# A change to a kernel

A Trainium2 kernel in raw Bass. Each change is traced through the code before it is run; then its result is given, and at the end why.

## The inputs

The reference program's inputs, by name, type and shape:

~~~text
x: float32 [6250, 256]
src: int32 [106250]
dst: int32 [106250]
edge_type_11: int32 [106250]
L0_gnn_weight: float32 [256, 256]
L0_gnn_bias: float32 [256]
L0_gnn_alpha: float32 [11, 1]
L0_mix_Wqkv: float32 [256, 768]
L0_mix_Wout: float32 [256, 256]
L0_mix_gamma: float32 [256]
L0_ffn_sW1: float32 [256, 256]
L0_ffn_sb1: float32 [256]
L0_ffn_sW2: float32 [256, 128]
L0_ffn_sb2: float32 [128]
L0_ffn_sW3: float32 [128, 256]
L0_ffn_sb3: float32 [256]
L0_ffn_eW1: float32 [4, 256, 128]
L0_ffn_eb1: float32 [4, 128]
L0_ffn_eW2: float32 [4, 128, 64]
L0_ffn_eb2: float32 [4, 64]
L0_ffn_eW3: float32 [4, 64, 256]
L0_ffn_eb3: float32 [4, 256]
L0_ffn_gW: float32 [256, 4]
L0_ffn_gb: float32 [4]
~~~

## The kernel

This version passes the check below. Parts that the changes do not touch are left out, as marked.

~~~python
from contextlib import ExitStack
import concourse.bass as bass
from concourse import mybir
F32 = mybir.dt.float32
I32 = mybir.dt.int32
ALU = mybir.AluOpType
ACT = mybir.ActivationFunctionType
AX = mybir.AxisListType
P = 128
EPS = 1e-5
HEADS = 8
COL_SHIFT, ROW_SHIFT, ID_BITS, REL_MASK = 4, 17, 13, 15
ID_MASK = (1 << ID_BITS) - 1
BIAS = 1 << 30
PAD_ROW = 8000
class Tally:
    def __init__(self, eng, sem):
        self.eng, self.sem, self.count, self.marks = eng, sem, 0, 0
    def mark(self, ins):
        ins.then_inc(self.sem, 1)
        self.count = self.count + 1
        self.marks += 1
    def settle(self):
        self.eng.wait_ge(self.sem, self.count)
class FinalUnits:
    def __init__(self, eng, unit_rows, units):
        self.eng = eng
        self.unit_rows, self.units = unit_rows, units
        self.begun = eng.alloc_register(f"units_begun_{eng.engine.name}")
        eng.reg_mov(self.begun, 0)
    def next(self):
        return self.eng.snap(self.begun, min_val=0, max_val=self.units - 1)
    def left(self):
        return self.eng.If(self.eng.snap(self.begun, min_val=0, max_val=self.units) < self.units)
    def run_left(self, unit):
        steps = 5
        with self.eng.Fori(0, self.units // steps):
            with self.left():
                with self.eng.Fori(0, steps):
                    with self.left():
                        unit(self.next())
    def begin(self):
        self.eng.reg_add(self.begun, self.begun, 1)
    def due(self, info):
        n = self.eng.snap(self.begun, min_val=0, max_val=self.units)
        return self.eng.If(n * self.unit_rows + (self.unit_rows - 1) < info[0])
def load_info(nc, eng, body_info, i, rows, count):
    _, vals = nc.values_load_multi_w_load_instructions(
        body_info[:].rearrange("o b c -> o (b c)")[0:1, bass.ds(i * 4, count)], engines=[eng.engine], min_val=0,
        max_val=rows - 1,
        skip_runtime_bounds_check_because="clamped to the last node when unpacked, and rows are not negative")
    return vals
def either(eng, tallies, case, one, other):
    at = [(t.count, t.marks) for t in tallies]
    with eng.If(case):
        one()
    ends = [t.marks for t in tallies]
    for t, (count, marks) in zip(tallies, at):
        t.count, t.marks = count, marks
    with eng.Else():
        other()
    assert ends == [t.marks for t in tallies]
def repeat(eng, tally, body, first, end):
    start = tally.count
    body(first, False)
    per = tally.count - start
    with eng.Fori(first + 1, end) as i:
        if per:
            tally.count = i * per + (start - first * per)
        body(i, True)
    tally.count = start + per * (end - first)
def program(nc, x, src, dst, edge_type, gnn_w, gnn_b, alpha, wqkv, wout, gamma,
            sw1, sb1, sw2, sb2, sw3, sb3, ew1, eb1, ew2, eb2, ew3, eb3, gw, gb, out):
    N, D = x.shape
    E = src.shape[0]
    R = alpha.shape[0]
    K2 = D // P
    U = 125
    UNITS = N // U
    PAIRS = UNITS // 2
    DH = D // HEADS
    SCALE = float(DH) ** -0.5
    NE, EH1, EH2 = ew1.shape[0], ew1.shape[2], ew2.shape[2]
    assert N % (2 * U) == 0 and D == 256 and E % U == 0 and N < PAD_ROW < 1 << ID_BITS
    ECOLS = E // U
    NCOLS = N // U
    MSGS = 2 * E + N
    BITS = (MSGS - 1).bit_length()
    COLS = (1 << BITS) // P
    BLOCKS = COLS // P
    TILES = -(-MSGS // P)
    RING = 16
    HALF = RING // 2
    WINDOW = 64
    PAIR_ACC = 2
    BODIES = -(-TILES // RING)
    HALF_ACC = RING + 1
    BODY_ACC = 2 * HALF_ACC
    TILE_END = BODIES * RING + 1
    WCOLS = -(-BODIES * RING // (PAIRS + 1))
    assert RING <= WCOLS and WCOLS * (PAIRS + 1) <= COLS
    WIDE = -(-(N + P) // D) * D
    CHUNK = 10
    CHUNKS = UNITS // CHUNK
    GROUP = CHUNK // 2
    assert UNITS % CHUNK == 0 and UNITS * D <= K2 * WIDE and 4 * PAIRS < BODIES
    GT0 = D + U
    with ExitStack() as ctx:
        def sb(name, shape, dt=F32):
            return ctx.enter_context(nc.sbuf_tensor(name, shape, dt))
        def sem(name):
            return ctx.enter_context(nc.semaphore(name))
        ctx.enter_context(nc.allow_non_contiguous_dma(reason="bias columns of a few hundred elements"))
        xn_dram = nc.dram_tensor("xn_dram", (N, D), F32).ap()
        xnt_dram = nc.dram_tensor("xnt_dram", (P, UNITS, K2 * U), F32).ap()
        xb_dram = nc.dram_tensor("xb_dram", (N, D), F32).ap()
        base_dram = nc.dram_tensor("base_dram", (N, D), F32).ap()
        bank = [ctx.enter_context(nc.psum_tensor(f"bank{i}", [P, 512], F32)) for i in range(8)]
        wqkv_s = sb("wqkv_s", [P, K2, 3 * D])
        wout_s = sb("wout_s", [P, K2, D])
        gnnw_s = sb("gnnw_s", [P, K2, D])
        sw1_s = sb("sw1_s", [P, K2, D])
        sw2_s = sb("sw2_s", [P, K2, P])
        sw3_s = sb("sw3_s", [P, D])
        ew1_s = sb("ew1_s", [P, K2, NE, EH1])
        ew2_s = sb("ew2_s", [P, NE, EH2])
        ew3_s = sb("ew3_s", [P, NE // 2, D])
        gw_s = sb("gw_s", [P, K2, NE])
        sb1_s = sb("sb1_s", [P, K2])
        sb2_s = sb("sb2_s", [P, 1])
        eb1_s = sb("eb1_s", [P, NE])
        eb2_s = sb("eb2_s", [P, NE // 2])
        b5_s = sb("b5_s", [NE + 1, D])
        gamma_b = sb("gamma_b", [P, D])
        gnnb_b = sb("gnnb_b", [P, D])
        gb_b = sb("gb_b", [P, NE])
        alpha_b = sb("alpha_b", [P, R])
        ident = sb("ident", [P, P])
        ones = sb("ones", [P, P])
        zeros = sb("zeros", [1, P])
        iota_p = sb("iota_p", [P, 1], I32)
        bit_i = sb("bit_i", [P, 7], I32)
        sign = sb("sign", [P, 7])
        before = sb("before", [P, NE, NE])
        expert_i = sb("expert_i", [NE, 2, 2, EH2], I32)
        spread = sb("spread", [NE, NE // 2, P])
        carrier = sb("carrier", [P, 1])
        newton = sb("newton", [P, 2])
        mdif = sb("mdif", [P, 2])
        half_pow = sb("half_pow", [P, 1])
        nodes = sb("nodes", [P, WIDE])
        xin = sb("xin", [P, 2, D])
        xnt = sb("xnt", [P, 2, K2, U])
        t0 = sb("t0", [P, 2, D])
        t1 = sb("t1", [P, 2, D])
        t2 = sb("t2", [P, 2, D])
        stats = sb("stats", [P, 2, 6])
# ... lines 158 to 172 left out
        e2g = sb("e2g", [P, 2, NE // 2, U])
        g5 = sb("g5", [P, 2, NE + 1])
        g5t = sb("g5t", [NE + 1, 2, U])
        gs = sb("gs", [P, 2, 8, NE])
        gsq = sb("gsq", [P, 2, 3, NE, NE])
# ... lines 178 to 226 left out
        q_q, q_sub, q_exp, q_norm, q_tr, q_trc, q_o, q_var, q_rstd, q_ln, q_base = (sem(n) for n in (
            "q_q", "q_shifted", "q_exp", "q_softmax", "q_transposed", "q_t", "q_mix", "q_var", "q_rstd",
            "q_layernorm", "q_base"))
# ... lines 230 to 235 left out
        f_keep, f_gate_order = sem("f_residual_kept"), sem("f_gate_order")
        f_p, f_pe, f_g, f_gt, f_gtc, f_gb, f_e2g, f_o, f_res = (sem(n) for n in (
            "f_gates", "f_gatesexp", "f_weights", "f_weights_turned", "f_weights_t", "f_spread", "f_gated",
            "f_out", "f_result"))
        turns, at_, plain = [], 0, [[(512 * q, 512 * q + 512, 1.0)] for q in range(4)]
        for k in range(8, BITS + 1):
# ... lines 242 to 246 left out
            elif k < BITS:
                signs = [[(P * c, P * c + P, -1.0 if c >> (k - 14) & 1 else 1.0) for c in range(4 * q, 4 * q + 4)]
                         for q in range(4)]
            else:
                signs = plain
            turns.append((at_, signs))
# ... lines 253 to 255 left out
        NW = 20
        @block.sync
        def _(sp):
# ... lines 259 to 290 left out
            def rows_of(u):
                return u * U if isinstance(u, int) else sp.snap(u * U)
            t = Tally(sp, s_order["sp"])
            def p1(c, warm):
                at = c * CHUNK if not warm else sp.snap(c * CHUNK)
                at5 = c * CHUNK + GROUP if not warm else sp.snap(c * CHUNK + GROUP)
                for g, a in ((0, at), (1, at5)):
                    sp.wait_ge(n_trc, c * CHUNK + GROUP * (g + 1))
                    sp.dma_start(xnt_dram[:, bass.ds(a, GROUP), :],
                                 xnt_ring[:, GROUP * g:GROUP * g + GROUP].rearrange("p m k n -> p m (k n)")
                                 ).then_inc(n_tstore[g], 16)
                sp.wait_ge(n_xn, c * CHUNK + CHUNK)
                sp.dma_start(xn_dram.rearrange("(u p) d -> p u d", p=U)[:, bass.ds(at, CHUNK), :],
                             x_all[0:U, bass.ds(at, CHUNK), :]).then_inc(n_store, 16)
            repeat(sp, t, p1, 0, CHUNKS)
            def xb(b, warm):
                at = [rows_of(2 * b + s) for s in range(2)]
                for s in range(2):
                    if warm:
                        sp.wait_ge(b_sum, 2 * b + s - 1)
                    sp.dma_start(xin[0:U, s], x[bass.ds(at[s], U), :]).then_inc(b_ld[s], 16)
                for s in range(2):
                    sp.wait_ge(b_sum, 2 * b + s + 1)
                    sp.dma_start(xb_dram[bass.ds(at[s], U), :], t2[0:U, s]).then_inc(b_st[s], 16)
# ... lines 315 to 318 left out
            def load_xnt(b, freed, count):
                at = 2 * b if isinstance(b, int) else sp.snap(2 * b)
                if count is not None:
                    sp.wait_ge(freed, count)
                sp.dma_start(xnt[:].rearrange("p s k n -> p s (k n)"),
                             xnt_dram[:, bass.ds(at, 2), :]).then_inc(s_tl, 16)
            def p2(b, warm):
                load_xnt(b, c_kv, 2 * b if warm else None)
            repeat(sp, t, p2, 0, PAIRS)
            def load_x(b):
                at = [rows_of(2 * b + s) for s in range(2)]
                for s in range(2):
                    sp.dma_start(xin[0:U, s], xb_dram[bass.ds(at[s], U), :]).then_inc(s_xl[s], 16)
            def store_base(b):
                at = [rows_of(2 * b + s) for s in range(2)]
                for s in range(2):
                    sp.wait_ge(q_base, 2 * b + s + 1)
                    sp.dma_start(base_dram[bass.ds(at[s], U), :], t2[0:U, s]).then_inc(s_stored[s], 16)
# ... lines 337 to 340 left out
            def p3(b, warm):
                if not isinstance(b, int) or b < PAIRS - 1:
                    load_xnt(b + 1, q_q, 2 * b + 2)
                store_base(b - 2)
                load_x(b - 1)
# ... lines 346 to 354 left out
            def load_base(n):
                at = sp.snap(n * U)
                sp.wait_ge(q_base, n + UNITS)
                sp.dma_start(xin[0:U, 0], base_dram[bass.ds(at, U), :]).then_inc(s_xl[0], 16)
                final.begin()
# ... lines 360 to 366 left out
        def _(pool):
            t = Tally(pool, s_pl)
            t.mark(pool.memset(ident[:], 0.0))
            t.mark(pool.memset(ones[:], 1.0))
            t.mark(pool.memset(half_pow[:], -0.5))
            pool.memset(zeros[:], 0.0).then_inc(s_const, 1)
            t.mark(pool.memset(g5[:], 1.0))
            t.mark(pool.memset(before[:], 1.0))
            t.settle()
            pool.affine_select(out=ident[:], in_=ident[:], compare_op=ALU.not_equal, fill=1.0, base=0,
                               pattern=[[-1, P]], channel_multiplier=1).then_inc(s_const, 1)
            pool.affine_select(out=before[:], in_=before[:], compare_op=ALU.is_gt, fill=0.0, base=0,
# ... lines 379 to 388 left out
            def xb(b, warm):
                for s in range(2):
                    if warm:
                        pool.wait_ge(b_st[s], 16 * b)
                    pool.wait_ge(b_ld[s], 16 * b + 16)
                    pool.tensor_tensor(t2[0:U, s], xin[0:U, s], gnnb_b[0:U], ALU.add).then_inc(b_sum, 1)
# ... lines 395 to 401 left out
            def gathers(i, warm):
                for j in range(RING):
                    if j % HALF == 0:
                        t.settle()
                        pool.wait_ge(g_idx, 2 * i + j // HALF + 1)
                        t.mark(pool.tensor_tensor(carrier[0:1], half_pow[0:1], half_pow[0:1], ALU.add))
                    pool.indirect_dma_start(gath[:, j], None, xn_dram[:, :],
                                            bass.IndirectOffsetOnAxis(ap=cols[:, j:j + 1], axis=0)).then_inc(g_in[j], 16)
            repeat(pool, t, gathers, 0, BODIES)
        @block.scalar
        def _(act):
# ... lines 413 to 415 left out
            def p1(c, warm):
                for m in range(CHUNK + 1):
                    u = c * CHUNK + m
                    if m < CHUNK:
                        act.wait_ge(n_xn, u + 1)
                        if warm or m >= 2:
                            act.wait_ge(n_tr, u - 1)
                        act.copy(t0[0:U, m % 2], x_all[0:U, bass.ds(u, 1), :].rearrange("p a d -> p (a d)")
                                 ).then_inc(n_cp, 1)
                    if m >= 1:
                        act.wait_ge(n_tr, u)
                        if warm and m == 1:
                            act.wait_ge(n_tstore[0], 16 * c)
                            act.wait_ge(n_kt, c * CHUNK)
                        if warm and m == GROUP + 1:
                            act.wait_ge(n_tstore[1], 16 * c)
                        act.copy(xnt_ring[:, m - 1], bank[(m - 1) % 2][:, 0:K2 * U].rearrange("p (k n) -> p k n", k=K2)
                                 ).then_inc(n_trc, 1)
            repeat(act, t, p1, 0, CHUNKS)
            act.wait_ge(m_row, 1)
            act.copy(nkrow[:], bank[2][0:1, 0:D].rearrange("p (k n) -> p k n", k=K2)).then_inc(m_rowc, 1)
            for n, (to, signs) in enumerate(turns):
                for q in (1, 3):
                    act.wait_ge(s_turn, 4 * n + q + 1)
                    for lo, hi, sc in signs[q]:
                        last = act.activation((sort_a, sort_b)[to][:, lo:hi], bank[q][:, lo - 512 * q:hi - 512 * q],
                                              ACT.Copy, scale=sc)
                    last.then_inc(s_eva, 1)
            def p2(b, warm):
                for s in range(2):
                    u = 2 * b + s
                    act.wait_ge(c_kv, u + 1)
                    if warm:
                        act.wait_ge(c_ctx, u - 1)
                    act.activation(t0[0:U, s], bank[4 + s][0:U, 0:D], ACT.Exp).then_inc(c_exp, 1)
                    act.copy(t1[0:U, s], bank[4 + s][0:U, D:2 * D]).then_inc(c_v, 1)
            repeat(act, t, p2, 0, PAIRS)
            def p3(b, warm):
                for s in range(2):
                    u = 2 * b + s
                    act.wait_ge(q_sub, u + 1)
                    if warm:
                        act.wait_ge(q_tr, u - 1)
                    for h in range(HEADS):
                        last = act.activation(t0[0:U, s, h * DH:(h + 1) * DH], bank[2 + s][0:U, h * DH:(h + 1) * DH],
                                              ACT.Exp, bias=head[0:U, s, 2, h:h + 1])
                    last.then_inc(q_exp, 1)
                for s in range(2):
                    u = 2 * b + s
                    act.wait_ge(q_tr, u + 1)
                    if warm:
                        act.wait_ge(q_o, u - 1)
                    act.copy(h1t[:, s], bank[4 + s][:, 0:K2 * U].rearrange("p (k n) -> p k n", k=K2)).then_inc(q_trc, 1)
            repeat(act, t, p3, 0, PAIRS)
            final = FinalUnits(act, U, UNITS)
            def weights_out(n):
                act.wait_ge(f_gt, n)
                act.copy(g5t[:, 0], bank[4][0:NE + 1, GT0:GT0 + U]).then_inc(f_gtc, 1)
            def result_out(n):
                at = n * U - U if isinstance(n, int) else act.snap(nc.s_assert_within(n * U - U, 0, N - U))
                act.wait_ge(f_res, n)
                act.dma_start(out[bass.ds(at, U), :], t2[0:U, 0]).then_inc(s_stored[0], 16)
            def gate_part(n):
                act.wait_ge(f_zn, n)
                act.copy(t1[0:U, 1], t1[0:U, 0]).then_inc(f_keep, 1)
                act.wait_ge(f_gl, n)
                act.activation(gs[0:U, 0, 1], gs[0:U, 0, 0], ACT.Exp).then_inc(f_ge, 1)
                act.wait_ge(f_p, n)
                act.activation(gs[0:U, 0, 4], gs[0:U, 0, 3], ACT.Exp).then_inc(f_pe, 1)
                act.wait_ge(f_h, n)
                for k in range(K2):
                    act.activation(h1t[:, 0, k], bank[5][:, k * U:k * U + U], ACT.Relu, bias=sb1_s[:, k:k + 1])
                for e in range(NE):
                    last = act.activation(e1t[:, 0, e], bank[6][:, e * U:e * U + U], ACT.Relu, bias=eb1_s[:, e:e + 1])
                last.then_inc(f_relu, 1)
                weights_out(n)
                act.wait_ge(f_2, n)
                act.activation(h2t[:, 0], bank[5][:, D:D + U], ACT.Relu, bias=sb2_s[:, 0:1]).then_inc(f_h2, 1)
            def unit(acc, n):
                act.wait_ge(g_acc, acc)
                act.copy(xnt[:, 0], agg[:, :, bass.ds(n * U, U)]).then_inc(f_ag, 1)
                with act.If(n > 0):
                    gate_part(n)
                act.wait_ge(f_tr, n + 1)
                act.copy(t3t[:, 0], bank[4][:, D:D + K2 * U].rearrange("p (k n) -> p k n", k=K2)).then_inc(f_znt, 1)
                with act.If(n > 0):
                    result_out(n)
                final.begin()
            for s in range(2):
                act.wait_ge(s_stored[s], 16 * PAIRS)
            with act.Fori(2 * PAIRS, BODIES) as i:
                with final.due(load_info(nc, act, body_info, i, N, 1)):
                    n = final.next()
                    unit(BODY_ACC * i - HALF_ACC, n)
            final.run_left(lambda n: unit(BODY_ACC * BODIES, n))
            gate_part(UNITS)
            result_out(UNITS)
        @block.vector
        def _(dve):
            t = Tally(dve, s_v)
            def do(ins):
                t.mark(ins)
                t.settle()
            V = nc.vector
            dve.wait_ge(s_const, 6)
            for b in range(7):
                t.mark(V.tensor_scalar(bit_i[:, b:b + 1], iota_p[:], b, 1, ALU.logical_shift_right, ALU.bitwise_and))
            t.mark(V.memset(kmax[:], -3.0e38))
# ... lines 524 to 529 left out
            A, B = sort_a, sort_b
# ... lines 531 to 547 left out
            def compare(j, k, negated=False, ready=False):
# ... lines 549 to 553 left out
                def pick(y, x0, x1, op):
                    todo.append((y, x0, x1, op))
# ... lines 556 to 558 left out
                for part in parts_of:
# ... lines 560 to 567 left out
                    for d in range(2):
                        for lo in range(2):
                            op = ALU.min if lo == d else ALU.max
                            mid = 0 if m == 1 else slice(0, m)
                            pick(vo[:, :, d, mid, lo], va[:, :, d, mid, 0], va[:, :, d, mid, 1], op)
                for n, (y, x0, x1, op) in enumerate(todo):
                    if negated:
                        ins = V.scalar_tensor_tensor(y, x1, -1.0, x0, ALU.mult, op)
                    else:
                        ins = V.tensor_tensor(y, x0, x1, op)
                    if ready and n + 1 in (len(todo) // 2, len(todo)):
                        ins.then_inc(s_key, 1)
                        nready += 1
                        if n + 1 == len(todo):
                            dve.wait_ge(s_key, nready)
                    else:
                        t.mark(ins)
                t.settle()
                at = 1 - at
            nturn = 0
            def turn():
                nonlocal at, nturn
                signs = turns[nturn][1]
                for q in (0, 2):
                    dve.wait_ge(s_turn, 4 * nturn + q + 1)
                    for lo, hi, sc in signs[q]:
                        t.mark(V.tensor_scalar(buf[1 - at][:, lo:hi], bank[q][:, lo - 512 * q:hi - 512 * q], sc, None,
                                               ALU.mult))
                t.settle()
                nturn += 1
                dve.wait_ge(s_eva, 2 * nturn)
                at = 1 - at
            for k in range(1, 8):
                for j in range(k - 1, -1, -1):
                    compare(j, k if k < 7 else None, ready=(k == 7 and j == 0))
            for c in range(CHUNKS):
                dve.wait_ge(s_x[c], 16)
# ... lines 605 to 621 left out
            KLAG = 4
            def p1(c, warm):
                for m in range(CHUNK + KLAG):
                    u = c * CHUNK + m
                    if m < CHUNK:
                        xu = x_all[0:U, bass.ds(u, 1)].rearrange("p a d -> p (a d)")
                        V.tensor_scalar(xu, xu, mean_all[0:U, bass.ds(u, 1)], rstd_all[0:U, bass.ds(u, 1)],
                                        ALU.subtract, ALU.mult).then_inc(n_xn, 1)
                    if m >= KLAG:
                        dve.wait_ge(n_kt, u - KLAG + 1)
                        dve.wait_ge(n_kmax, u - KLAG)
                        V.tensor_tensor(kmax[:], bank[3 + (m - KLAG) % 5][:, 0:K2 * U].rearrange("p (k n) -> p k n", k=K2),
                                        kmax[:], ALU.max).then_inc(n_kmax, 1)
# ... lines 635 to 638 left out
            for k in range(8, BITS + 1):
                turn()
                for j in range(k - 1, 6, -1):
                    compare(j - 7, None if k == BITS else k - 7, negated=(j == k - 1), ready=(j == 7))
                turn()
                for j in range(6, -1, -1):
# ... lines 645 to 647 left out
            S, T = buf[at], buf[1 - at]
# ... lines 649 to 659 left out
            for c in range(3):
                b0 = 1 if c == 0 else 0
                t.mark(V.tensor_copy(body_info[:, b0:BODIES, c],
                                     half_row[:, 2 * b0 + c - 1:2 * BODIES + c - 2:2]))
# ... lines 664 to 669 left out
            def weights(at):
                t.settle()
                for r in range(R):
                    t.mark(V.tensor_scalar(parts[:, r], Ti[:, bass.ds(at, WCOLS)], float(r), alpha_b[:, r:r + 1],
                                           ALU.is_equal, ALU.mult))
                t.settle()
                t.mark(V.tensor_reduce(wgt[:, bass.ds(at, WCOLS)], parts[:].rearrange("p r c -> p c r"), AX.X, ALU.add))
            def unpack_cols(tile0, j0):
                V.tensor_scalar(cols[:, j0:j0 + HALF], Si[:, bass.ds(tile0, HALF)], COL_SHIFT, ID_MASK,
                                ALU.logical_shift_right, ALU.bitwise_and).then_inc(g_idx, 1)
# ... lines 680 to 683 left out
            def rows_from(table, at, count):
                _, vals = nc.values_load_multi_w_load_instructions(
                    table[0:1, bass.ds(at, count)], engines=[dve.engine], min_val=0, max_val=N - 1,
                    skip_runtime_bounds_check_because="clamped to the last node when unpacked, and rows are not negative")
                return vals
            def one_hot(i, j, r0, width):
                tile = RING * i + j
                V.tensor_scalar(hot[:, j, 0:width], nodes[:, bass.ds(r0, width)], row_f[:, bass.ds(tile, 1)],
                                wgt[:, bass.ds(tile, 1)], ALU.is_equal, ALU.mult).then_inc(g_hot, 1)
            def add_window(b, r0, width):
                window = agg[:, :, bass.ds(r0, width)]
                return V.tensor_tensor(window, bank[b][:, 0:K2 * width].rearrange("p (k n) -> p k n", k=K2), window,
                                       ALU.add)
            def accumulate_half(i, half, r0):
                dve.wait_ge(g_mm, RING * i + HALF * (half + 1))
                if half or not isinstance(i, int) or i > 0:
                    dve.wait_ge(g_acc, BODY_ACC * i + HALF_ACC * half)
                add_window(half, r0, WINDOW).then_inc(g_acc, HALF_ACC)
            def narrow_body(i, started, beside, rows):
                for j in range(RING):
                    if j == PAIR_ACC and started:
                        accumulate_half(i - 1, 1, rows[0])
                        unpack_cols(RING * i + HALF, HALF)
                    if j == HALF + PAIR_ACC:
                        accumulate_half(i, 0, rows[1])
                        unpack_cols(RING * i + RING, 0)
                    one_hot(i, j, rows[2] if j >= HALF else rows[1], WINDOW)
                    if j in beside:
                        beside[j]()
# ... lines 713 to 730 left out
            def gather_body(i, started, beside, tallies, info=None):
                info = info or load_info(nc, dve, body_info, i, N, 4)
                either(dve, tallies, info[3] < 1, lambda: narrow_body(i, started, beside, info),
                       lambda: wide_body(i, started, beside, info))
            repeat(dve, t, lambda i, warm: gather_body(i, warm, {12: lambda: weights(WCOLS * i + WCOLS)}, [t]), 0,
                   PAIRS)
            dve.wait_ge(c_end, K2)
# ... lines 738 to 749 left out
            def moments(t, units):
                def do(ins):
                    t.mark(ins)
                    t.settle()
                for q, unit in enumerate(units):
                    t.mark(V.bn_stats(stats[0:U, q], unit))
                t.settle()
                w = len(units)
                st = stats[0:U, 0:w]
                mean, var, dif = mv[0:U, 0:w, 0], mv[0:U, 0:w, 1], mdif[0:U, 0:w]
                t.mark(V.tensor_tensor(mean, st[:, :, 1], st[:, :, 4], ALU.add))
                t.mark(V.tensor_tensor(dif, st[:, :, 1], st[:, :, 4], ALU.subtract))
                do(V.tensor_tensor(var, st[:, :, 2], st[:, :, 5], ALU.add))
                t.mark(V.tensor_scalar(mean, mean, 0.5, None, ALU.mult))
                t.mark(V.tensor_scalar(var, var, 1.0 / D, EPS, ALU.mult, ALU.add))
                do(V.scalar_tensor_tensor(dif, dif, 0.25, dif, ALU.mult, ALU.mult))
                do(V.tensor_tensor(var, var, dif, ALU.add))
                y, a = rstd[0:U, 0:w, 0], newton[0:U, 0:w]
                do(V.tensor_scalar(y.bitcast(I32), var.bitcast(I32), 1, None, ALU.logical_shift_right))
                do(V.tensor_scalar(y.bitcast(I32), y.bitcast(I32), -1.0, float(0x5F3759DF), ALU.mult, ALU.add))
                for _ in range(3):
                    do(V.tensor_tensor(a, y, y, ALU.mult))
                    do(V.scalar_tensor_tensor(a, a, -0.5, var, ALU.mult, ALU.mult))
                    do(V.scalar_tensor_tensor(y, a, 1.5, y, ALU.add, ALU.mult))
            def mix_norm(b):
                for s in range(2):
                    dve.wait_ge(q_o, 2 * b + s + 1)
                moments(t, [bank[6][0:U, 0:D], bank[7][0:U, 0:D]])
                for s in range(2):
                    V.scalar_tensor_tensor(t1[0:U, s], bank[6 + s][0:U, 0:D], mv[0:U, s, 0:1], gamma_b[0:U],
                                           ALU.subtract, ALU.mult).then_inc(q_ln, 1)
                dve.wait_ge(q_ln, 2 * b + 2)
                for s in range(2):
                    dve.wait_ge(s_xl[s], 16 * b + 16)
                    dve.wait_ge(s_stored[s], 16 * b)
                    V.scalar_tensor_tensor(t2[0:U, s], t1[0:U, s], rstd[0:U, s], xin[0:U, s], ALU.mult,
                                           ALU.add).then_inc(q_base, 1)
            def p3_steps(b, warm):
                def heads_max():
                    for s in range(2):
                        q = bank[2 + s][0:U, 0:D].rearrange("p (h d) -> p h d", h=HEADS)
                        dve.wait_ge(q_q, 2 * b + s + 1)
                        t.mark(V.tensor_reduce(head[0:U, s, 0], q, AX.X, ALU.max))
                    t.settle()
                    for s in range(2):
                        V.tensor_scalar(head[0:U, s, 2], head[0:U, s, 0], -1.0, None, ALU.mult).then_inc(q_sub, 1)
                def heads_scale():
                    for s in range(2):
                        e = t0[0:U, s].rearrange("p (h d) -> p h d", h=HEADS)
                        dve.wait_ge(q_exp, 2 * b + s + 1)
                        do(V.tensor_reduce(head[0:U, s, 0], e, AX.X, ALU.add))
                        do(V.reciprocal(head[0:U, s, 1], head[0:U, s, 0]))
                        V.tensor_tensor(e, e, head[0:U, s, 1].unsqueeze(2).to_broadcast([U, HEADS, DH]),
                                        ALU.mult).then_inc(q_norm, 1)
                steps = {9: heads_max, 15: heads_scale}
                if warm:
                    steps[3] = lambda: mix_norm(b - 2)
                return steps
            gather_body(PAIRS, True, p3_steps(0, False), [t])
            gather_body(PAIRS + 1, True, p3_steps(1, False), [t])
            repeat(dve, t, lambda i, warm: gather_body(i, True, p3_steps(i - PAIRS, True), [t]), PAIRS + 2, 2 * PAIRS)
            mix_norm(PAIRS - 2)
            mix_norm(PAIRS - 1)
            final = FinalUnits(dve, U, UNITS)
            f = Tally(dve, f_order)
            V.memset(carrier[64:65], 0.0).then_inc(f_keep, 1)
            HEAD_STEPS, GATE_STEPS = 19, 12
            fg = Tally(dve, f_gate_order)
            V.memset(carrier[96:97], 0.0).then_inc(f_gate_order, GATE_STEPS)
            def experts(n):
                dve.wait_ge(f_2, n)
                for q in range(NE // 2):
                    last = V.tensor_scalar(e2t[:, 0, q], bank[7][:, q * U:q * U + U], eb2_s[:, q:q + 1], 0.0,
                                           ALU.add, ALU.max)
                last.then_inc(f_e2, 1)
                dve.wait_ge(f_e2, n)
                dve.wait_ge(f_gb, n)
                V.tensor_tensor(e2g[:, 0], e2t[:, 0], bank[3][:, 0:2 * U].rearrange("p (q n) -> p q n", q=2),
                                ALU.mult).then_inc(f_e2g, 1)
            def result(n):
                dve.wait_ge(f_o, n)
                dve.wait_ge(f_keep, n + 1)
                dve.wait_ge(s_stored[0], n * 16 + (16 * PAIRS - 16))
                V.tensor_tensor(t2[0:U, 0], bank[2][0:U, D:2 * D], t1[0:U, 1], ALU.add).then_inc(f_res, 1)
            def residual(n):
                assert f.marks % HEAD_STEPS == 0
                f.count = n * HEAD_STEPS
                dve.wait_ge(f_keep, n + 1)
                dve.wait_ge(f_y, n + 1)
                dve.wait_ge(s_xl[0], n * 16 + (16 * PAIRS + 16))
                V.tensor_tensor(t1[0:U, 0], bank[4][0:U, 0:D], xin[0:U, 0], ALU.add).then_inc(q_base, 1)
                dve.wait_ge(q_base, n + (UNITS + 1))
                moments(f, [t1[0:U, 0]])
                V.tensor_scalar(t0[0:U, 0], t1[0:U, 0], mv[0:U, 0, 0:1], rstd[0:U, 0], ALU.subtract,
                                ALU.mult).then_inc(f_zn, 1)
            def gates(n):
                def do(ins):
                    fg.mark(ins)
                    fg.settle()
                assert fg.marks % GATE_STEPS == 0
                fg.count = n * GATE_STEPS
                g = gs[0:U, 0]
                h = head[0:U, 0, 0]
                dve.wait_ge(f_log, n)
                do(V.tensor_tensor(g[:, 0], bank[3][0:U, D:D + NE], gb_b[0:U], ALU.add))
                do(V.tensor_reduce(h[:, 0:1], g[:, 0], AX.X, ALU.max))
                V.tensor_scalar(g[:, 0], g[:, 0], h[:, 0:1], None, ALU.subtract).then_inc(f_gl, 1)
                dve.wait_ge(f_ge, n)
                do(V.tensor_reduce(h[:, 0:1], g[:, 1], AX.X, ALU.add))
                do(V.reciprocal(h[:, 1:2], h[:, 0:1]))
                V.tensor_scalar(g[:, 3], g[:, 1], h[:, 1:2], None, ALU.mult).then_inc(f_p, 1)
                dve.wait_ge(f_p, n)
                mine = g[:, 3].unsqueeze(2).to_broadcast([U, NE, NE])
                other = g[:, 3].unsqueeze(1).to_broadcast([U, NE, NE])
                sq = gsq[0:U, 0]
                fg.mark(V.tensor_tensor(sq[:, 0], other, mine, ALU.is_gt))
                do(V.tensor_tensor(sq[:, 1], other, mine, ALU.is_equal))
                do(V.tensor_tensor(sq[:, 1], sq[:, 1], before[0:U], ALU.mult))
                do(V.tensor_tensor(sq[:, 2], sq[:, 1], sq[:, 0], ALU.add))
                do(V.tensor_reduce(g[:, 5], sq[:, 2], AX.X, ALU.add))
                dve.wait_ge(f_pe, n)
                do(V.scalar_tensor_tensor(g[:, 6], g[:, 5], 1.5, g[:, 4], ALU.is_lt, ALU.mult))
                do(V.tensor_reduce(h[:, 2:3], g[:, 6], AX.X, ALU.add))
                do(V.reciprocal(h[:, 3:4], h[:, 2:3]))
                V.tensor_scalar(g5[0:U, 0, 0:NE], g[:, 6], h[:, 3:4], None, ALU.mult).then_inc(f_g, 1)
            def after_first(n, step):
                def run():
                    with dve.If(n > 0):
                        step(n)
                return run
            def unit_steps(n):
                return {4: after_first(n, gates), 8: after_first(n, experts), 9: lambda: residual(n),
                        10: after_first(n, result)}
            with dve.Fori(2 * PAIRS, BODIES) as i:
                info = load_info(nc, dve, body_info, i, N, 4)
                with final.due(info):
                    n = final.next()
                    gather_body(i, True, unit_steps(n), [f, fg], info)
                    final.begin()
                with dve.Else():
                    gather_body(i, True, {}, [], info)
            accumulate_half(BODIES - 1, 1, rows_from(half_row, 2 * BODIES - 1, 1)[0])
            def rest(n):
                steps = unit_steps(n)
                for j in sorted(steps):
                    steps[j]()
                final.begin()
            final.run_left(rest)
            gates(UNITS)
            experts(UNITS)
            result(UNITS)
        @block.tensor
        def _(pe):
            M = nc.tensor.matmul
            pe.wait_ge(s_const, 7)
            pe.wait_ge(s_w, 16 * (NW + 1))
            def turn_unit(src_ap, s, to, o, done):
                for k in range(K2):
                    last = pe.transpose(to[:, o + k * U:o + k * U + U], src_ap[:, k * P:(k + 1) * P], ident[0:U, 0:U])
                last.then_inc(done, 1)
            t = Tally(pe, s_order["pe"])
            def p1(c, warm):
                for m in range(CHUNK + 1):
                    u = c * CHUNK + m
                    if m < CHUNK:
                        pe.wait_ge(n_cp, u + 1)
                        if warm or m >= 2:
                            pe.wait_ge(n_trc, u - 1)
                        turn_unit(t0[0:U, m % 2], 0, bank[m % 2], 0, n_tr)
                    if m >= 1:
                        pe.wait_ge(n_trc, u)
                        if warm or m >= 6:
                            pe.wait_ge(n_kmax, u - 5)
                        for f in range(K2):
                            for k in range(K2):
                                last = M(bank[3 + (m - 1) % 5][:, f * U:f * U + U],
                                         wqkv_s[:, k, D + f * P:D + f * P + P], xnt_ring[:, m - 1, k],
                                         start=(k == 0), stop=(k == K2 - 1))
                        last.then_inc(n_kt, 1)
            repeat(pe, t, p1, 0, CHUNKS)
            pe.wait_ge(m_neg, 1)
            for k in range(K2):
                last = pe.transpose(bank[2][0:1, k * P:(k + 1) * P], nkmax[:, k:k + 1], ident[:])
            last.then_inc(m_row, 1)
            pe.wait_ge(m_rowc, 1)
            for n, (to, _) in enumerate(turns):
                for q in range(4):
                    if q % 2 == 0:
                        pe.wait_ge(s_key, 2 * n + q // 2 + 1)
                    for c in range(4 * q, 4 * q + 4):
                        last = pe.transpose(bank[q][:, (c - 4 * q) * P:(c - 4 * q + 1) * P],
                                            (sort_a, sort_b)[1 - to][:, c * P:(c + 1) * P], ident[:])
                    last.then_inc(s_turn, 1)
            def narrow_body(i, started, beside):
# ... lines 944 to 977 left out
            def sums(i, started, beside, info=None):
                info = info or load_info(nc, pe, body_info, i, N, 4)
                either(pe, [], info[3] < 1, lambda: narrow_body(i, started, beside),
                       lambda: wide_body(i, started, beside))
            def p2_steps(b, warm):
                def kv():
# ... lines 984 to 990 left out
                              stop=(k == K2 - 1))
                        for k in range(K2):
                            M(bank[4 + s][0:U, 0:D], xnt[:, s, k], wqkv_s[:, k, D:2 * D], start=(k == 0), stop=False)
                        M(bank[4 + s][0:U, 0:D], ones[0:1, 0:U], nkrow[:].rearrange("p k n -> p (k n)"), start=False,
                          stop=True).then_inc(c_kv, 1)
                def context():
                    for s in range(2):
                        u = 2 * b + s
                        pe.wait_ge(c_exp, u + 1)
                        pe.wait_ge(c_v, u + 1)
                        for k in range(K2):
                            M(bank[6 + k][:, 0:D], t1[0:U, s, k * P:(k + 1) * P], t0[0:U, s],
                              start=not warm and s == 0, stop=False, skip_group_check=True)
                            last = M(bank[6 + k][:, D:D + 1], t0[0:U, s, k * P:(k + 1) * P], ones[0:U, 0:1],
                                     start=False, stop=False, skip_group_check=True)
                        last.then_inc(c_ctx, 1)
                return {1: kv, 9: context}
            pe.wait_ge(g_idx, 2)
            repeat(pe, t, lambda i, warm: sums(i, warm, p2_steps(i, warm)), 0, PAIRS)
            for k in range(K2):
                M(bank[6 + k][:, 0:D], zeros[:], b5_s[0:1], start=False, stop=True, skip_group_check=True)
                M(bank[6 + k][:, D:D + 1], zeros[:], ones[0:1, 0:1], start=False, stop=True,
                  skip_group_check=True).then_inc(c_end, 1)
            pe.wait_ge(w_ctx, 1)
            pe.wait_ge(s_constv, 1)
            for k in range(K2):
                last = M(bank[4][:, k * D:k * D + D], ctx_t[:, k], wout_s[:, k], start=True, stop=True)
            last.then_inc(w_mm, 1)
            pe.wait_ge(w_done, K2)
            def p3_steps(b, warm):
                def query():
                    pe.wait_ge(s_tl, 16 * (PAIRS + 1) + 16 * b)
                    for s in range(2):
                        if warm:
                            pe.wait_ge(q_exp, 2 * b + s - 1)
                        for k in range(K2):
                            last = M(bank[2 + s][0:U, 0:D], xnt[:, s, k], wqkv_s[:, k, 0:D], start=(k == 0),
                                     stop=(k == K2 - 1))
                        last.then_inc(q_q, 1)
                def turn_query():
                    for s in range(2):
                        pe.wait_ge(q_norm, 2 * b + s - 1)
                        turn_unit(t0[0:U, s], s, bank[4 + s], 0, q_tr)
                def mix():
                    for s in range(2):
                        pe.wait_ge(q_trc, 2 * b + s - 1)
                        for k in range(K2):
                            last = M(bank[6 + s][0:U, 0:D], h1t[:, s, k], mix_w[:, k], start=(k == 0),
                                     stop=(k == K2 - 1))
                        last.then_inc(q_o, 1)
                return {0: query, 2: turn_query, 10: mix} if warm else {0: query}
            repeat(pe, t, lambda i, warm: sums(i, True, p3_steps(i - PAIRS, warm)), PAIRS, 2 * PAIRS)
            last_steps = p3_steps(PAIRS, True)
            last_steps[2]()
            pe.wait_ge(q_ln, 2 * PAIRS - 2)
            last_steps[10]()
            final = FinalUnits(pe, U, UNITS)
            def turn_weights(n):
                pe.wait_ge(f_g, n)
                pe.transpose(bank[4][0:NE + 1, GT0:GT0 + U], g5[0:U, 0], ident[0:U, 0:U]).then_inc(f_gt, 1)
            def spread_weights(n):
                pe.wait_ge(f_gtc, n)
                for q in range(NE // 2):
                    last = M(bank[3][:, q * U:q * U + U], spread[:, q], g5t[0:NE, 0], start=True, stop=True)
                last.then_inc(f_gb, 1)
            def mlp_out(n):
                pe.wait_ge(f_h2, n)
                pe.wait_ge(f_e2g, n)
                M(bank[2][0:U, D:2 * D], h2t[:, 0], sw3_s[:], start=True, stop=False)
                M(bank[2][0:U, D:2 * D], g5t[:, 0], b5_s[:], start=False, stop=False)
                for q in range(NE // 2):
                    last = M(bank[2][0:U, D:2 * D], e2g[:, 0, q], ew3_s[:, q], start=False, stop=(q == 1))
                last.then_inc(f_o, 1)
            def graph_out(n):
                pe.wait_ge(f_ag, n + 1)
                for k in range(K2):
                    last = M(bank[4][0:U, 0:D], xnt[:, 0, k], gnnw_s[:, k], start=(k == 0), stop=(k == K2 - 1))
                last.then_inc(f_y, 1)
            def turn_z(n):
                pe.wait_ge(f_zn, n + 1)
                turn_unit(t0[0:U, 0], 0, bank[4], D, f_tr)
            def first_layers(n):
                pe.wait_ge(f_znt, n + 1)
                for k in range(K2):
                    last = M(bank[3][0:U, D:D + NE], t3t[:, 0, k], gw_s[:, k], start=(k == 0), stop=(k == K2 - 1))
                last.then_inc(f_log, 1)
                for p in range(K2):
                    for k in range(K2):
                        M(bank[5][:, p * U:p * U + U], sw1_s[:, k, p * P:p * P + P], t3t[:, 0, k],
                          start=(k == 0), stop=(k == K2 - 1))
                for e in range(NE):
                    for k in range(K2):
                        last = M(bank[6][:, e * U:e * U + U], ew1_s[:, k, e], t3t[:, 0, k], start=(k == 0),
                                 stop=(k == K2 - 1))
                last.then_inc(f_h, 1)
            def second_layers(n):
                pe.wait_ge(f_relu, n)
                for k in range(K2):
                    M(bank[5][:, D:D + U], sw2_s[:, k], h1t[:, 0, k], start=(k == 0), stop=(k == K2 - 1))
                for e in range(NE):
                    p0 = EH2 * (e % 2)
                    last = M(bank[7][p0:p0 + EH2, (e // 2) * U:(e // 2) * U + U], ew2_s[:, e], e1t[:, 0, e],
                             start=True, stop=True)
                last.then_inc(f_2, 1)
            def after_first(n, step):
                def run():
                    with pe.If(n > 0):
                        step(n)
                return run
            def unit_steps(n):
                return {0: lambda: graph_out(n), 4: after_first(n, turn_weights), 5: after_first(n, second_layers),
                        7: after_first(n, spread_weights), 9: after_first(n, mlp_out), 10: lambda: turn_z(n),
                        RING: lambda: first_layers(n)}
            with pe.Fori(2 * PAIRS, BODIES) as i:
                info = load_info(nc, pe, body_info, i, N, 4)
                with final.due(info):
                    n = final.next()
                    sums(i, True, unit_steps(n), info)
                    final.begin()
                with pe.Else():
                    sums(i, True, {}, info)
            def rest(n):
                steps = unit_steps(n)
                for j in sorted(steps):
                    steps[j]()
                final.begin()
            final.run_left(rest)
            second_layers(UNITS)
            turn_weights(UNITS)
            spread_weights(UNITS)
            mlp_out(UNITS)
_INS = ["x", "src", "dst", "edge_type_11", "L0_gnn_weight", "L0_gnn_bias", "L0_gnn_alpha", "L0_mix_Wqkv",
        "L0_mix_Wout", "L0_mix_gamma", "L0_ffn_sW1", "L0_ffn_sb1", "L0_ffn_sW2", "L0_ffn_sb2", "L0_ffn_sW3",
        "L0_ffn_sb3", "L0_ffn_eW1", "L0_ffn_eb1", "L0_ffn_eW2", "L0_ffn_eb2", "L0_ffn_eW3", "L0_ffn_eb3",
        "L0_ffn_gW", "L0_ffn_gb"]
def kernel(**inputs):
    import numpy as _np
    import concourse.bacc as _bacc
    from concourse import mybir as _mybir
    from concourse.bass_utils import run_bass_kernel_spmd as _run
    nc = _bacc.Bacc("TRN2", target_bir_lowering=False, num_devices=1)
    arrays, args = {}, []
    for name in _INS:
        a = _np.ascontiguousarray(inputs[name])
        arrays[f"in_{name}_dram"] = a
        args.append(nc.dram_tensor(f"in_{name}_dram", a.shape, _mybir.dt.from_np(a.dtype), kind="ExternalInput").ap())
    shape = inputs["x"].shape
    args.append(nc.dram_tensor("out_0_dram", shape, _mybir.dt.float32, kind="ExternalOutput").ap())
    program(nc, *args)
    r = _run(nc, [arrays], core_ids=[0])
    return r.results[0]["out_0_dram"]
~~~

## The check

Each version is built for the chip and then run in the instruction-level simulator with its race detector on. The run must end, and the outputs must be finite and agree with the reference within bounds. A version can fail by a data race, a semaphore race, a deadlock, NaN or inf, wrong values, a read of memory that it has not written, or a refusal by the build. The simulator fills memory that was never written with NaN and refuses most reads of bytes that still belong to an earlier tile.

## Change 1, to the kernel above

~~~diff
--- before.py
+++ after.py
@@ -801,9 +801,9 @@
                         do(V.reciprocal(head[0:U, s, 1], head[0:U, s, 0]))
                         V.tensor_tensor(e, e, head[0:U, s, 1].unsqueeze(2).to_broadcast([U, HEADS, DH]),
                                         ALU.mult).then_inc(q_norm, 1)
-                steps = {9: heads_max, 15: heads_scale}
+                steps = {6: heads_max, 15: heads_scale}
                 if warm:
-                    steps[3] = lambda: mix_norm(b - 2)
+                    steps[9] = lambda: mix_norm(b - 2)
                 return steps
             gather_body(PAIRS, True, p3_steps(0, False), [t])
             gather_body(PAIRS + 1, True, p3_steps(1, False), [t])
@@ -878,8 +878,8 @@
                         step(n)
                 return run
             def unit_steps(n):
-                return {4: after_first(n, gates), 8: after_first(n, experts), 9: lambda: residual(n),
-                        10: after_first(n, result)}
+                return {4: after_first(n, gates), 8: lambda: residual(n), 9: after_first(n, experts),
+                        15: after_first(n, result)}
             with dve.Fori(2 * PAIRS, BODIES) as i:
                 info = load_info(nc, dve, body_info, i, N, 4)
                 with final.due(info):
@@ -1038,12 +1038,12 @@
                             last = M(bank[6 + s][0:U, 0:D], h1t[:, s, k], mix_w[:, k], start=(k == 0),
                                      stop=(k == K2 - 1))
                         last.then_inc(q_o, 1)
-                return {0: query, 2: turn_query, 10: mix} if warm else {0: query}
+                return {0: query, 2: turn_query, 11: mix} if warm else {0: query}
             repeat(pe, t, lambda i, warm: sums(i, True, p3_steps(i - PAIRS, warm)), PAIRS, 2 * PAIRS)
             last_steps = p3_steps(PAIRS, True)
             last_steps[2]()
             pe.wait_ge(q_ln, 2 * PAIRS - 2)
-            last_steps[10]()
+            last_steps[11]()
             final = FinalUnits(pe, U, UNITS)
             def turn_weights(n):
                 pe.wait_ge(f_g, n)
@@ -1099,7 +1099,7 @@
                 return run
             def unit_steps(n):
                 return {0: lambda: graph_out(n), 4: after_first(n, turn_weights), 5: after_first(n, second_layers),
-                        7: after_first(n, spread_weights), 9: after_first(n, mlp_out), 10: lambda: turn_z(n),
+                        7: after_first(n, spread_weights), 9: lambda: turn_z(n), 10: after_first(n, mlp_out),
                         RING: lambda: first_layers(n)}
             with pe.Fori(2 * PAIRS, BODIES) as i:
                 info = load_info(nc, pe, body_info, i, N, 4)
~~~

### Trace

1. Hunks in order.
 - DVE `p3_steps`: `heads_max` moves from step 9 to 6 (banks 2, 3, `head`, `q_sub`). `mix_norm(b - 2)` moves from 3 to 9 (banks 6, 7, t1, t2, xin, `q_ln`, `q_base`).
 - DVE final `unit_steps`: `residual` moves from 9 to 8 (bank 4, t1, t0, `f_zn`). `experts` moves from 8 to 9 (banks 7, 3, e2t, e2g). `result` moves from 10 to 15 (bank 2, t2).
 - PE `p3_steps`: `mix` moves from 10 to 11 (banks 6, 7, `q_o`), and `last_steps[10]` becomes `last_steps[11]`.
 - PE final `unit_steps`: `turn_z` now runs at 9 (bank 4) and `mlp_out` at 10 (bank 2).

2. Does the early `heads_max` starve? It waits `q_q, 2 * b + s + 1`, which `query` gives at PE step 0 of the same body. `query(b)` waits `q_exp, 2 * b + s - 1`: for b=2, s=0 that is 3, and `heads_scale` of body 1 already waited for 4. Its `s_tl` load is issued by SP iteration b-1. That iteration follows `store_base(b-4)` of iteration b-2, whose `q_base` comes from DVE body b-2. Nothing there needs DVE step 7 of body b. `head[.., 2]` is rewritten after `heads_scale` of b-1 waited `q_exp`, so ACT's bias reads are over.

3. Can `mix` overwrite banks 6, 7 before `mix_norm` has read them? `mix` waits only `q_trc`, so the order rests on `g_hot`. On DVE, `narrow_body` runs `one_hot(j)` and then `beside[j]()`. `mix_norm(b-2)` at step 9 contains `dve.wait_ge(q_ln, 2 * b + 2)` after its bank reads, so `one_hot(10)` follows those reads. PE's `mix` at 11 follows the tile-10 matmul if that matmul waits for its hot tile. PE's `narrow_body` and both wide bodies are left out, so the exact `g_hot` lines are not visible. First trip: b=2 reads pair 0, while PE body 2 writes pair 1. Last: the tail's `pe.wait_ge(q_ln, 2 * PAIRS - 2)` matches `mix_norm(PAIRS - 2)`, and key 11 exists for b=PAIRS. No fault is printed here.

4. Does `mix_norm` at 9 block SP or itself? For b=2 it needs `q_o` at 2 (PE body 1, step 11), `s_xl` at 16 (`load_x(0)`) and `s_stored` at 0. For a middle b it needs `s_stored` at 16·(b-2), from `store_base(b-3)` in SP iteration b-1. All of these lie earlier. The marks on `t` per warm body are unchanged in number, so `repeat` still counts correctly.

5. Does the later `result(n)` lose t1[1]? It reads `t1[0:U, 1]` at step 15. The next write is ACT's `act.copy(t1[0:U, 1], t1[0:U, 0])` in `gate_part(n+1)`. ACT first passes `result_out(n)` with `act.wait_ge(f_res, n)`, so the copy comes after the read. That line closes it.

6. Is bank 2 reused too soon? `mlp_out(n+1)` waits `f_h2, n+1`. ACT gives that in `gate_part(n+1)`, again behind `f_res >= n`. Closed.

7. With `experts` now behind `residual`, is bank 3 still read before `first_layers(n)` writes its columns from D? Earlier the chain ran `experts`, `f_zn`, `f_tr`, `f_znt`. Now `mlp_out(n)` at PE step 10 waits `f_e2g, n`, the increment of the very instruction that reads bank 3, and `first_layers` comes at step RING=16. Bank 7 is covered by the same wait.

8. Does the new final order deadlock? At n=1, DVE runs gates(1), residual(1), experts(1), result(1). Residual needs `f_keep` 2, given by ACT's first copy in `gate_part(1)`, and `f_y` 2, given at PE step 0. Experts needs `f_2` and `f_gb` from PE steps 5 and 7. Result needs `f_o` from PE step 10, whose inputs `f_h2` and `f_e2g` precede it. PE's `turn_z` at 9 needs `f_zn` 2 from DVE step 8. No cycle appears.

9. What did `residual` inherit from running after `experts`? It reads `bank[4][0:U, 0:D]`. Among the other users of bank 4 in the same unit are:
 - PE step 4, `pe.transpose(bank[4][0:NE + 1, GT0:GT0 + U], ...)`, after `f_g >= n`;
 - ACT, `act.copy(g5t[:, 0], bank[4][0:NE + 1, GT0:GT0 + U])`, after `f_gt >= n`, which gives `f_gtc`.

 With D=256 and U=125, GT0=381. The columns 381..505 and 0..255 are disjoint, but both lie in one 2 KiB bank of 512 fp32, and both include partitions 0..31. Before, `experts(n)` waited `f_gb >= n`. `spread_weights` gives that after `f_gtc`, so both accesses were complete before `residual`. That wait now comes after `residual`.

10. Do the remaining waits of `residual` order it? `f_keep, n + 1` is raised at the start of `gate_part(n)`, before ACT's exponentials. `f_y, n + 1` is raised by `graph_out` at PE step 0, before `turn_weights` at 4. `s_xl[0]` follows the previous `q_base` through SP. None is at or after `f_gt` or `f_gtc`.

 Could DVE's steps 5 to 8 supply an order? Printed, these are `one_hot` calls without waits. The `g_mm` wait at j=2 concerns body i-1, and the next is at j=10, after step 8. In the other direction, turn_weights needs only `f_g`, which gates(n) raises before residual begins, so it need not wait for residual either.

11. Take n=1 as it would run in `run_left`: sorted steps make `residual(1)` directly follow `gates(1)`. Gates ends with `.then_inc(f_g, 1)`. PE, waiting at `f_g >= 1`, starts its transpose into bank 4, while DVE, with `f_keep`=2, `f_y`=2 and the base row loaded, starts reading bank 4. ACT's later read of bank 4 is likewise unordered with it. A middle unit n=30 in the loop differs only by four one-hots. The Trainium skill's PSUM page states that two engines on one bank and quadrant at once collide, disjoint columns and read against read included. This is a real unordered pair for every n>0.

12. `turn_z(n)` also writes bank 4, columns 256..505, over the turned weights. PE passed `spread_weights` at 7, which waited `f_gtc >= n`, and `f_zn` covers the residual read. That access is ordered.

13. Weighing: the pipeline moves in p3 and the moved `result` close on printed lines, apart from the unseen `g_hot` waits. The moved `residual` loses the chain separating its bank 4 read from PE's transpose and ACT's copy. Values would probably stay finite and even right, since the columns differ, so the first failure forecast is a race report for a PSUM bank conflict on bank 4. The residual doubt is whether the detector judges by bank or only by bytes.

Verdict before the run: it fails with a data race (chance of passing: 11 in 100).

### Result

The version failed with a data race.

~~~text
PsumBankConflict: PSUM bank conflict (core 0): DVE READ(bank4) and the earlier PE WRITE(bank4) both use PSUM bank 4, partitions 0-31, and nothing orders them: the earlier instruction is PE instruction #3087 and engine DVE is only synchronized with PE instructions through #3078.
Prior Instruction I-8967 :  PE Matmult wait:S[f_weights]>=R[PE_PE_units_begun_PE_snap_8922] out=[dt.float32@bank4_set+381:[[512, 5], [1, 125]]] in=[dt.float32@ident_set:[[128, 125], [1, 125]], dt.float32@g5_set:[[10, 125], [1, 5]]] start_tensor_calc=True stop_tensor_calc=True is_transpose=True tile_size=(128, 32) tile_position=(0, 0)  update:S[f_weights_turned]++1
Current Instruction I-5624 : DVE TensorTensor wait:S[x_loaded0]>=R[DVE_tmp_5621] out=[dt.float32@t1_set:[[512, 125], [1, 256]]] in=[dt.float32@bank4_set:[[512, 125], [1, 256]], dt.float32@xin_set:[[512, 125], [1, 256]]] op=AluOpType.add  update:S[q_base]++1
~~~

## Trying a fix

Steps 9 to 11 found this. PE `Matmult`, waiting `f_weights` and raising `f_weights_turned`, is `turn_weights` at bank4 column 381; the DVE `TensorTensor` is `residual`. Its inherited order was `experts`' `f_gb` wait. `f_gtc >= n` restores it over both the transpose and ACT's copy.

~~~diff
--- before.py
+++ after.py
@@ -837,4 +837,5 @@
                 dve.wait_ge(f_keep, n + 1)
                 dve.wait_ge(f_y, n + 1)
+                dve.wait_ge(f_gtc, n)
                 dve.wait_ge(s_xl[0], n * 16 + (16 * PAIRS + 16))
                 V.tensor_tensor(t1[0:U, 0], bank[4][0:U, 0:D], xin[0:U, 0], ALU.add).then_inc(q_base, 1)
~~~

`f_gtc` is raised by ACT's copy, which itself waits `f_gt`, so both bank 4 accesses end before `residual` reads. At n = 0 the wait is empty. No cycle shows: `weights_out(n)` needs `gates(n)`, PE step 4 and the previous unit's `f_h`. The increment to n + 1 follows a later `gates`, hence this wait. Tally counts stay unchanged. The left-out wide bodies, or a conflict this one hid, remain the risk, a modest one. Chance of passing: 87 in 100.

The patched version passed the check.

The run confirms that `dve.wait_ge(f_gtc, n)` ends the reported conflict and deadlocks nowhere in the check; the patched version was not run on a chip. This cures the fault. It gives up the overlap of `residual(n)` with ACT's `gate_part(n)` as far as `weights_out(n)`. Every move of the change stays. A wait for `f_gb` in `residual` would also do, but it comes later.

## Why change 1 failed

The deciding rule is in the Trainium skill's PSUM page: two engines on one bank and quadrant at once collide, even at disjoint columns. In the passing kernel, `experts(n)` ran before `residual(n)`, and its `dve.wait_ge(f_gb, n)` protected the bank 4 read. On a chip an overlap raises `PSUM_COLLISION`, and colliding readers mostly get wrong data; not run.

The trace in hindsight. Steps 9 to 11 decided it: they found the lost `f_gb` wait, checked each wait left in `residual`, and followed `f_g` to the transpose.

Step 9 is false where it says "both include partitions 0..31": the transpose writes `NE + 1` = 5 partitions, 0 to 4; what is shared is the quadrant.

The result settles step 13's doubt: for two engines in PSUM the checker judges by bank and quadrant, not only by bytes. Step 13's ground for values "even right", that the columns differ, is false for a chip: by that page colliding reads return wrong data at disjoint columns too. The values were not seen here.

The second pair of steps 9 and 11, ACT's copy against `residual`, is likely real but not named by the message; in the patched version the `f_gtc` wait orders it too. Step 3 rested on left-out `g_hot` waits, and no conflict on banks 6 or 7 was reported in the patched version.

To carry over. When a step is moved ahead of another on the same engine, list the waits it inherited from that step and check what each one ordered. In PSUM, look in every bank it touches for another engine's access in the same quadrant that nothing now orders, disjoint columns included.
